# A change to a kernel

A Trainium2 kernel in raw Bass. Each change is traced through the code before it is run; then its result is given, and at the end why.

## The inputs

From the reference program:

~~~python
kernel_name = 'mk_decoder_preln_d2_seqx_r4_7da46f'
~~~

The reference program's inputs, by name, type and shape:

~~~text
x: float32 [2, 1024, 256]
ctx_1024: float32 [2, 154, 256]
mask_BxSxS2_bk1: bool [2, 1024, 154]
L0_attn_Wq: float32 [256, 512]
L0_attn_Wk: float32 [256, 1024]
L0_attn_Wv: float32 [256, 512]
L0_attn_Wb: float32 [256, 8]
L0_attn_Wa: float32 [256, 4]
L0_attn_Wg: float32 [256, 256]
L0_attn_Wo: float32 [256, 256]
L0_attn_A_log: float32 [4]
L0_attn_dt_bias: float32 [4]
L0_attn_wq_conv: float32 [512, 4]
L0_attn_wk_conv: float32 [1024, 4]
L0_attn_wv_conv: float32 [512, 4]
L0_attn_o_norm_weight: float32 [64]
L0_xattn_Wq: float32 [1024, 256]
L0_xattn_bq: float32 [1024]
L0_xattn_Wkv: float32 [2048, 256]
L0_xattn_bkv: float32 [2048]
L0_xattn_Wo: float32 [256, 1024]
L0_xattn_bo: float32 [256]
L0_ffn_Wg: float32 [256, 8]
L0_ffn_W1: float32 [8, 256, 1024]
L0_ffn_b1: float32 [8, 1024]
L0_ffn_W2: float32 [8, 1024, 256]
L0_ffn_b2: float32 [8, 256]
L1_attn_Wqkv: float32 [768, 256]
L1_attn_Wproj: float32 [256, 256]
L1_attn_bproj: float32 [256]
L1_xattn_Wq: float32 [256, 256]
L1_xattn_bq: float32 [256]
L1_xattn_Wk: float32 [256, 256]
L1_xattn_bk: float32 [256]
L1_xattn_Wv: float32 [256, 256]
L1_xattn_bv: float32 [256]
L1_xattn_Wo: float32 [256, 256]
L1_xattn_bo: float32 [256]
L1_ffn_gate_w: float32 [32, 256]
L1_ffn_gate_bias: float32 [32]
L1_ffn_expert_gate: float32 [32, 128, 256]
L1_ffn_expert_up: float32 [32, 128, 256]
L1_ffn_expert_down: float32 [32, 256, 128]
L1_ffn_shared_gate: float32 [256, 256]
L1_ffn_shared_up: float32 [256, 256]
L1_ffn_shared_down: float32 [256, 256]
~~~

## The kernel

This version passes the check below. Parts that the changes do not touch are left out, as marked.

~~~python
from contextlib import ExitStack
import numpy as np
import concourse.bass as bass
from concourse import mybir
F32 = mybir.dt.float32
F32R = mybir.dt.float32r
BF16 = mybir.dt.bfloat16
I32 = mybir.dt.int32
U8 = mybir.dt.uint8
ALU = mybir.AluOpType
ACT = mybir.ActivationFunctionType
AX = mybir.AxisListType.X
P = 128
B, T, D = 2, 1024, 256
NT = B * T // P
TB = T // P
KD = D // P
# ... lines 18 to 21 left out
H, DK, DV, NH, KSZ = 4, 128, 64, 2, 4
R = P // B
CT = R // NH
NC = T // CT
NB = 8
BT_ = T // NB
CB = BT_ // CT
NCH = (H * DK + NH * H * DK + NH * H * DV) // P
LEVELS = [1, 2, 4, 8, 16, 32]
XH, XD = 16, 64
NE0, FF, CAP = 8, 1024, 512
DIGIT = 3
AH, AD, WIN = 16, 16, 128
# ... lines 35 to 39 left out
RW = 292
# ... lines 41 to 68 left out
    at, n = {}, 0
    for k, a in c.items():
        at[k] = (n, a.shape[1])
# ... lines 72 to 84 left out
    def __init__(self, sem, n=0):
        self.sem, self.n, self.at = sem, n, {}
    def mark(self, *step):
        self.n += 1
        self.at[step] = self.n
class Bank:
    def __init__(self, ap, filled, emptied):
        self.ap, self.filled, self.emptied, self.n, self.at = ap, filled, emptied, 0, {}
    def turn(self, *step):
        self.n += 1
        self.at[step] = self.n
# ... lines 96 to 98 left out
    def wait_ge(self, sem, value):
        if value > self.known.get(id(sem), 0):
            self.e.wait_ge(sem, value)
            self.known[id(sem)] = value
    def step(self, instruction):
        self.n += 1
        instruction.then_inc(self.own, 1)
    def settle(self):
        self.wait_ge(self.own, self.n)
def bc(ap, n):
    return ap.unsqueeze(len(ap.shape)).broadcast_to(list(ap.shape) + [n])
def program(nc, a, out, stages="ABCDEF"):
    _, at, _, _ = constant_arrays()
    with ExitStack() as ctx:
        def sem(name):
            return ctx.enter_context(nc.semaphore(name))
# ... lines 115 to 119 left out
        def sb(name, shape, dt=F32, ctx=ctx):
            return ctx.enter_context(nc.sbuf_tensor(name, shape, dt))
# ... lines 122 to 124 left out
        X = sb("X", [P, NT, D])
# ... lines 126 to 133 left out
        wa = sb("wa", [P, 8192])
        XT = sb("XT", [P, KD, B * T])
        ctxT, b_bk, c_wg = sb("ctxT", [P, KD, B * S2]), sb("b_bk", [P, XH * XD // P]), sb("c_wg", [P, KD, 32])
        around_c = ctx.enter_context(ExitStack())
        wb = sb("wb", [P, 8192], ctx=around_c)
        const = lambda k: wide[:, at[k][0]:at[k][0] + at[k][1]]
        ident, ones = const("ident"), const("ones")
# ... lines 141 to 152 left out
        rows = wa[:, 4 * 3 * D:4 * 3 * D + NT * RW].rearrange("p (n d) -> p n d", n=NT)
# ... lines 154 to 157 left out
        def load_constants(y):
            def load_x(i):
                tiles = slice(i * NT // 4, (i + 1) * NT // 4)
# ... lines 161 to 168 left out
        def weight_view(name, w, lo, part=P):
            k, n = a[name].shape[0] // part, a[name].shape[1]
            return w[0:part, lo:lo + k * n].rearrange("p (k n) -> p k n", k=k), lo + k * n
        def by_rows(name, part=P):
# ... lines 173 to 209 left out
        def ln_emptied(e, k, n2):
            e.wait_ge(ln_home[k, n2].emptied, ln_home[k, n2].at["ln", k, n2])
# ... lines 212 to 217 left out
        def ln_dve(v, s):
            what, k, n2 = s
            tiles = (2 * n2, 2 * n2 + 1)
# ... lines 221 to 287 left out
        NTH = NT // 2
# ... lines 289 to 335 left out
        def route_dve(v, s):
# ... lines 337 to 342 left out
            tiles = slice(h * NTH, (h + 1) * NTH)
# ... lines 344 to 429 left out
        xh, xl, wp, parts_of = [], [], [], {}
        whole = lambda part: part.bitcast(F32)
# ... lines 432 to 442 left out
                c.e.activation(xh[i][:, :, :], XT[:, :, i * 4 * P:(i + 1) * 4 * P], ACT.Copy).then_inc(parts_of["x_high"].sem, 1)
# ... lines 444 to 455 left out
        def stage_a(sx):
            t_ = lambda name, shape, dt=F32: sb("a_" + name, shape, dt, ctx=sx)
            wqkv, lo = weight_view("a_wqkv", wa, 0)
# ... lines 459 to 462 left out
            def place(home, *shape):
                w, first = spare[home]
                n = int(np.prod(shape))
                spare[home][1] += n
                assert first + n <= 8192, (home, first + n)
                letters = "abcdef"[:len(shape)]
                return w[:, first:first + n].rearrange(f"p ({' '.join(letters)}) -> p {' '.join(letters)}",
                                                       **dict(zip(letters, shape)))
            convw = t_("convw", [P, NCH, KSZ])
            alog, dtb, onw = t_("alog", [P, H]), t_("dtb", [P, H]), t_("onw", [P, DV])
            w_in = weights_in["A"]
            U4 = [P, NC, H]
# ... lines 475 to 486 stand in the diff
            xx = [place("wa", 2, H, R), place("wa", 2, H, R)]
            y_ = [place("wa", H, R), place("wa", H, R)]
            nt = [place("wa", H, R), place("wa", H, R)]
            vp = [place("wa", H, DV), place("wa", H, DV), place("wa", H, DV)]
            btm = [t_(f"btm{i}", [P, H, CT]) for i in range(3)]
# ... lines 492 to 498 stand in the diff
            kdc = [t_(f"kdc{i}", [P, CB, H]) for i in range(3)]
            svs = [t_(f"sv{i}", [P, CB, H]) for i in range(2)]
            qe = [t_(f"qe{i}", [P, 2, H]) for i in range(3)]
# ... lines 502 to 512 left out
            GT, eGT = t_("GT", [P, B, R]), t_("eGT", [P, B * (R + CT)])
# ... lines 514 to 516 left out
            tiles = list(range(H, 3 * H)) + list(range(H)) + list(range(3 * H, NCH))
            first_acc = kn[1][:].rearrange("p c h d -> p (c h d)").rearrange("p (u b t) -> p u b t", u=8, b=B)
            turns = [(0, i) for i in range(8, 11)] + [(n, i) for n in range(1, NB) for i in range(NCH)]
            def acc_of(n, c):
                i = tiles.index(c)
                return acc[:, turns.index((n, i)) % 3] if (n, i) in turns else first_acc[:, i % 11]
            def before_in_acc(n, c):
                i = tiles.index(c)
                if (n, i) in turns:
# ... lines 526 to 538 stand in the diff
            proj0 = [("proj", 0, q) for q in tiles]
            stats_of = lambda k: [("stat", "A", n2) for n2 in halves[k:k + 1]]
            normed = lambda k: [(what, "A", halves[k]) for what in ("norm", "ln")]
# ... lines 542 to 548 stand in the diff
            order += [("edge", 0), conv0[11]]
            order += [("small", 0)] + silu0[10:12] + [proj0[12], ("decay", 0), proj0[13]]
            def conv_of(t):
                n, q = (t + 7) // 4, (t + 7) % 4
                return [(n, i) for i in tiles[4 * q:4 * q + 4]] if 1 <= n < NB else []
            tapped, active = [], []
            def advance(slot, tile=None):
                fill[slot] += ([("proj",) + tile] if tile else []) + [("conv",) + x for x in tapped] + [("silu",) + x for x in active]
                active[:], tapped[:] = list(tapped), [tile] if tile else []
            for t in range(-2, NC + 4):
                C, A_, B_ = t, t + 1, t + 2
# ... lines 560 to 566 stand in the diff
                else:
# ... lines 568 to 573 stand in the diff
                                          (-4, 4, ("sq", 3)), (-4, 5, ("root",)), (-3, 0, ("small",)), (-3, 5, ("qs",)),
                                          (-3, 2, ("decay",)), (-3, 3, ("grow", 0)), (-2, 3, ("grow", 1)), (-2, 4, ("qn",)),
                                          (-1, 3, ("grow", 2)), (0, 3, ("grow", 3)), (5, 1, ("var",)), (5, 5, ("rvar",)), (7, 3, ("out",))):
# ... lines 577 to 606 left out
            for s in order:
                k, what, i = ("A",) + s, s[0], None
                if what in ("stat", "norm", "ln"):
                    plan_ln(s, banks[halves.index(s[2]) % 2])
                elif what == "proj":
                    j = tiles.index(s[2])
                    i = (2, 3, 4, 7)[j % 4] if s[1] == 0 else (0, 4, 7)[j % 3] if s[1] == 1 and j < 8 else 0
                elif what == "conv":
# ... lines 615 to 622 stand in the diff
                    gate_dve.mark(s[1])
                    if s[1] != 1:
                        gate_act.mark(s[1])
# ... lines 626 to 674 left out
                elif what == "var":
                    for c in (o_var, o_exp):
                        c.mark(s[1])
                elif what == "rvar":
                    o_root.mark(s[1])
                if i is not None:
                    at[s] = banks[i]
                    banks[i].turn(*k)
            last = ("proj", NB - 1, tiles[-1])
            wqkv_used.append((at[last].filled, at[last].at[("A",) + last]))
            x_done["A"] = [(banks[4].emptied, banks[4].n)]
            filled = lambda e, *s: e.wait_ge(at[s].filled, at[s].at[("A",) + s])
            emptied = lambda e, *s: e.wait_ge(at[s].emptied, at[s].at[("A",) + s])
            free = lambda e, *s: e.wait_ge(at[s].emptied, at[s].at[("A",) + s] - 1)
            turn = lambda b, *s: banks[b].at[("A",) + s]
            heads = lambda ap, n=R: ap[:, 0:H * n].rearrange("p (h n) -> p h n", h=H)
            both = lambda b: slice(b * R, (b + 1) * R)
            flat = lambda x: x.rearrange("p h d -> p (h d)")
            block = const("block")
            def sync(y):
                y.e.dma_start(wba, by_rows("a_wba")).then_inc(wba_in, 16)
                y.e.dma_start(convw[:, :, :], a["a_conv"].rearrange("(c p) k -> p c k", p=P)).then_inc(w_in, 16)
                for name, tile in (("a_alog", alog), ("a_dtb", dtb), ("a_onw", onw)):
                    y.e.dma_start(tile[:, :], on_all(name)).then_inc(w_in, 16)
                for name, view in (("a_wqkv", wqkv), ("a_wg", wg), ("a_wo", wo)):
                    y.e.dma_start(view, by_rows(name)).then_inc(w_in, 16)
                emptied(y, "rows")
# ... lines 702 to 708 stand in the diff
                    elif n:
                        y.wait_ge(gate_dve.sem, gate_dve.at[2,])
# ... lines 711 to 721 stand in the diff
                    if what == "ln":
# ... lines 723 to 737 stand in the diff
                        b = at["z", 0]
                        for bb in range(B):
                            ln_emptied(t, "A", s[1] + bb * 4)
# ... lines 741 to 766 left out
                    elif what == "rows":
                        t.wait_ge(gate_dve.sem, gate_dve.at[2,])
                        free(t, *s)
                        t.e.transpose(b.ap[:, 0:P], line(G), ident).then_inc(b.filled, 1)
                    elif what == "kt":
                        _, n, cc = s
# ... lines 773 to 779 stand in the diff
                        t.wait_ge(q_squared.sem, q_squared.at[n,])
                        free(t, *s)
                        for pr in range(2):
                            for h in range(H):
                                i = t.e.matmul(b.ap[:, pr * H + h:pr * H + h + 1], qsq[:, pr, h].rearrange("p b t -> p (b t)"), ones[:, 0:1], start=True, stop=True,
                                               skip_group_check=True)
                        i.then_inc(b.filled, 1)
                    elif what == "vt":
                        c = s[1]
                        n, cc = c // CB, c % CB
                        t.wait_ge(silu_done.sem, silu_done.at[n, NCH - 1])
# ... lines 791 to 794 left out
                    elif what == "kq":
                        c = s[1]
                        n, cc = c // CB, c % CB
                        t.wait_ge(silu_done.sem, silu_done.at[n, H - 1])
# ... lines 799 to 809 stand in the diff
                        c = s[1]
                        emptied(t, "kq", c)
                        free(t, *s)
# ... lines 813 to 825 left out
                    elif what == "X":
                        _, c, l = s
                        free(t, *s)
                        y, xt = y_[c % 2], xx[c % 2][:, 1]
# ... lines 830 to 839 left out
                    elif what == "ks":
                        c = s[1]
                        n, cc = c // CB, c % CB
                        t.wait_ge(grown_ready.sem, grown_ready.at[n, cc])
                        if c:
                            t.wait_ge(banks[5].emptied, turn(5, "su", c - 1))
                            emptied(t, "su", c - 1)
                        else:
                            t.wait_ge(history.sem, 1)
# ... lines 849 to 855 stand in the diff
                        t.wait_ge(o.emptied, turn(7, "o", c // 2) - 1)
# ... lines 857 to 863 stand in the diff
                        emptied(t, "ks", c)
                        emptied(t, "X", c, LV - 1)
                        for h in range(H):
# ... lines 867 to 870 left out
                    elif what == "su":
                        c = s[1]
                        n, cc = c // CB, c % CB
# ... lines 874 to 919 left out
            def vector(v):
                par = const("par")
                for s in order:
                    what, b = s[0], at.get(s)
                    if what in ("stat", "norm"):
                        v.wait_ge(x_in[s[2] // 2], 16)
# ... lines 926 to 938 stand in the diff
                                v.settle()
                        i.then_inc(conv_done.sem, 1)
                    elif what == "gates":
                        beta, zz = z[:, :, 0:2 * H], z[:, :, 2 * H:3 * H]
                        over = lambda x: x[:, :].unsqueeze(1).broadcast_to([P, CP, H])
                        if s[1] == 0:
                            zb = at["z", 0]
                            v.wait_ge(w_in, 112)
# ... lines 947 to 971 left out
                    elif what == "sq" and s[1] == 0 and s[2] < CB - 1:
                        cc = s[2]
# ... lines 974 to 989 left out
                    elif what == "vt":
                        c = s[1]
                        filled(v, *s)
                        v.wait_ge(coef_ready.sem, coef_ready.at[c // CB,])
                        if c > 2:
                            emptied(v, "ks", c - 3)
                        v.e.tensor_tensor(vp[c % 3], heads(b.ap), bc(svs[c // CB % 2][:, c % CB, :], DV), ALU.mult).then_inc(b.emptied, 1)
                    elif what == "kq":
                        c = s[1]
# ... lines 999 to 1008 stand in the diff
                        mask = lambda w: masks[:, 0, w, :].unsqueeze(1).broadcast_to([P, H, R])
                        v.wait_ge(x_start.sem, x_start.at[c,])
                        v.e.copy_predicated(xx[c % 2][:, 1], mask(1), nt[c % 2])
                        filled(v, *s)
                        v.e.copy_predicated(xx[c % 2][:, 0], mask(0), heads(b.ap)).then_inc(b.emptied, 1)
# ... lines 1014 to 1055 left out
                    elif what == "out":
                        n = s[1]
                        xs = X[:].rearrange("p (b n) d -> p b n d", b=B)[:, :, n, :]
                        filled(v, *s)
                        v.e.tensor_tensor(xs, xs, b.ap.rearrange("p (b d) -> p b d", b=B), ALU.add).then_inc(b.emptied, 1)
            def scalar(c):
                for s in order:
                    what, b = s[0], at.get(s)
                    if what == "ln":
                        ln_act(c, s)
# ... lines 1066 to 1089 stand in the diff
                        if n > 1 and j >= 3 * H:
                            filled(c, "vt", CB * (n - 1) - 1)
                        elif n > 1:
                            filled(c, "kq", CB * (n - 1) - 1)
                            c.wait_ge(grown_ready.sem, grown_ready.at[n - 2, CB - 1])
                            c.wait_ge(q_squared.sem, q_squared.at[n - 2,])
                        c.wait_ge(conv_done.sem, conv_done.at[n, j])
# ... lines 1097 to 1106 left out
                    elif what == "gates" and s[1] == 2:
                        b6 = banks[6]
                        c.wait_ge(gate_dve.sem, gate_dve.at[2,])
                        for bb in range(B):
                            i = c.e.activation(GCe[:, :, bb, :].rearrange("p (c e) h -> p e c h", e=2),
                                               b6.ap[:, bb * P:(bb + 1) * P].rearrange("p (e c h) -> p e c h", e=2, h=H), ACT.Exp)
                        i.then_inc(b6.emptied, 1)
                        c.wait_ge(b6.emptied, turn(6, "gates", 1))
                        c.e.activation(eKd[:], eKd[:], ACT.Exp).then_inc(gate_act.sem, 1)
# ... lines 1116 to 1123 stand in the diff
                        _, n, cc = s
                        if n > 1:
                            filled(c, "su", CB * (n - 2) + cc)
                        filled(c, *s)
                        c.e.activation(kn[n % 2][:, cc], heads(b.ap, DK), ACT.Copy).then_inc(b.emptied, 1)
                    elif what == "sq" and (s[1] or s[2] == CB - 1):
                        _, n, cc = s
# ... lines 1131 to 1133 left out
                        if n:
                            c.wait_ge(coef_ready.sem, coef_ready.at[n - 1,])
                        for h in range(H):
                            i = c.e.activation(junk[:, h, :], kn[n % 2][:, cc, h, :], ACT.Square, accum_out=kss[:, cc, h:h + 1])
                        i.then_inc(squared.sem, 1)
                    elif what == "edge":
                        n = s[1]
                        c.wait_ge(shifted.sem, shifted.at[n,])
                        c.e.activation(E[n % 2][:], E[n % 2][:], ACT.Exp).then_inc(decayed.sem, 1)
# ... lines 1143 to 1152 stand in the diff
                        _, ch, l = s
                        filled(c, *s)
                        c.e.activation(y_[ch % 2], heads(b.ap), ACT.Copy).then_inc(b.emptied, 1)
                    elif what == "u":
                        ch = s[1]
                        c.wait_ge(ud_ready.sem, ud_ready.at[ch,])
                        c.e.activation(ut[ch % 2][:], heads(b.ap), ACT.Copy).then_inc(b.emptied, 1)
# ... lines 1160 to 1184 left out
            def gpsimd(g_):
# ... lines 1186 to 1188 left out
                rows = lambda x: x.rearrange("p c h r -> p (c h) r")
                for s in order:
# ... lines 1191 to 1193 left out
                    elif what == "stat" and s[2] >= 4:
                        pairs = lambda x: x.rearrange("p (b n) -> p b n", b=B)[:, :, 2 * s[2] - 8:2 * s[2] - 6]
                        var, r, t = (pairs(rs[:, q, :]) for q in range(3))
                        g_.wait_ge(ln_var.sem, ln_var.at["A", s[2]])
                        g_.step(g_.e.tensor_scalar(var, pairs(mv[:, :, 1]), EPS, None, ALU.add)); g_.settle()
                        g_.step(root(g_, r, var)); g_.settle()
                        newton(g_, r=r, var=var, t=t).then_inc(ln_rstd.sem, 2)
# ... lines 1201 to 1210 stand in the diff
                        if n:
                            g_.wait_ge(coef_ready.sem, coef_ready.at[n - 1,])
                        root(g_, rk[:], kss[:]).then_inc(root_exp.sem, 1)
                    elif what == "var":
                        n = s[1]
                        g_.wait_ge(o_var.sem, o_var.at[n,])
                        if n:
                            g_.wait_ge(o_root.sem, o_root.at[n - 1,])
                        root(g_, ors[:], ovar[:]).then_inc(o_exp.sem, 1)
                    elif what == "small":
                        n = s[1]
                        cs = slice(n * CB, (n + 1) * CB)
                        C = cn[:, n % 2]
# ... lines 1224 to 1233 left out
                    elif what == "shift":
# ... lines 1235 to 1239 left out
                        g_.e.tensor_tensor(e_, e_, const("after").unsqueeze(1).broadcast_to([P, CB * H, R]),
                                           ALU.add).then_inc(shifted.sem, 1)
                    elif what == "decay":
                        n = s[1]
                        e_ = rows(E[n % 2][:])
                        g_.wait_ge(decayed.sem, decayed.at[n,])
                        g_.wait_ge(coef_ready.sem, coef_ready.at[n,])
                        g_.e.tensor_tensor(e_, e_, bc(cn[:, n % 2].rearrange("p c h -> p (c h)"), R), ALU.mult).then_inc(e_ready.sem, 1)
# ... lines 1248 to 1256 stand in the diff
                        if c > 1:
                            filled(g_, "u", c - 2)
                        g_.e.tensor_copy(xx[c % 2].rearrange("p w h r -> p (w h) r"),
                                         block.unsqueeze(1).broadcast_to([P, 2 * H, R])).then_inc(x_start.sem, 1)
                    elif what == "ks":
                        c = s[1]
                        g_.wait_ge(gate_act.sem, gate_act.at[2,])
                        if c:
                            g_.wait_ge(banks[5].emptied, turn(5, "su", c - 1))
# ... lines 1266 to 1276 left out
        def stage_b(sx):
# ... lines 1278 to 1284 left out
            wqh, wql = (t_(n, [P, KD, XH * XD], F32R) for n in ("wqh", "wql"))
# ... lines 1286 to 1288 left out
            XH_, XL_ = ([t_(f"X{n}{i}", [P, KD, QB], F32R) for i in range(2)] for n in "HL")
            whole = lambda part: part.bitcast(F32)
# ... lines 1291 to 1297 left out
            k_in, v_in, q_in = sem("b_keys_in"), sem("b_values_in"), weights_in["B"]
            bq_scaled = sem("b_bq_scaled")
            max_ready, inverted, scaled, biased, w_high, w_low, out_high, x_high = (
# ... lines 1301 to 1374 left out
            last = at["out", NT - 1]
# ... lines 1376 to 1379 left out
            rows = lambda par: slice(par * XD, (par + 1) * XD)
# ... lines 1381 to 1406 left out
            def tensor(t):
                for s in order:
# ... lines 1409 to 1428 left out
                    elif what == "query":
# ... lines 1430 to 1433 left out
                        cols, x = slice(m * P, (m + 1) * P), [part[n2 % 2] for part in (XH_, XL_)]
# ... lines 1435 to 1438 left out
                    elif what == "score":
# ... lines 1440 to 1448 left out
                        for j in range(2):
                            for par in range(2):
                                m, r = 2 * q + j, rows(par)
                                i = t.e.matmul(pair(b[par].ap)[:, j, :], Q[n // 2 % 2][r, m, n % 2 * P:(n % 2 + 1) * P],
                                               KT[r, m, bb * S2:(bb + 1) * S2], start=True, stop=True,
                                               tile_position=(par * XD, 0), skip_group_check=True)
# ... lines 1455 to 1471 left out
                    elif what == "mix":
# ... lines 1473 to 1479 left out
                        for j in range(2):
                            for hf in range(2):
                                for par in range(2):
                                    i = t.e.matmul(b.ap[rows(par), j * P:(j + 1) * P], V[:, n // TB, hf, 4 * q + 2 * j + par, :],
                                                   PT[u % 2][:, par, j, hf, :], start=hf == 0, stop=hf == 1,
                                                   tile_position=(0, par * XD), skip_group_check=True)
# ... lines 1486 to 1611 left out
            def gpsimd(g):
                fence(g, "B")
                for s in order:
# ... lines 1615 to 1626 left out
                    elif s[0] == "bias":
                        n2 = s[1]
                        g.wait_ge(q_in, 64)
                        g.wait_ge(xn_ready.sem, xn_ready.at["B", n2])
                        both = X[:, 2 * n2:2 * n2 + 2, :]
                        g.e.tensor_tensor(both, both, bo[:, :].unsqueeze(1).broadcast_to([P, 2, D]), ALU.add).then_inc(biased.sem, 1)
            return tensor, vector, scalar, gpsimd, sync
        def stage_c(sx):
            t_ = lambda name, shape, dt=F32: sb("c_" + name, shape, dt, ctx=sx)
# ... lines 1636 to 1641 left out
            NU, NW, NR, FH, HW = 4 * NE0, 4, 8, FT // 4, 1024
            raw = [wa[:, i * HW:(i + 1) * HW] for i in range(NR)]
            wp = [t_(f"wp{i}", [P, 2, HW], F32R) for i in range(NW)]
            whole = lambda part: part.bitcast(F32)
# ... lines 1646 to 1649 left out
            S, least, rest = (t_(n, ET) for n in ("S", "least", "rest"))
# ... lines 1651 to 1653 left out
            CUT, MID = 3 * NT // 4, CAP // 2
# ... lines 1655 to 1672 left out
            both = lambda x: x[:].rearrange("p w e n -> p (w e n)")
# ... lines 1674 to 1679 left out
            counted, tied, coded, index_ready, weighed, high_done, split_done, ex_high, used, low_done, hidden, turned, listed, offset = (
# ... lines 1681 to 1756 left out
            def fetch(y, u):
                e_, cols = u // 4, slice(u % 4 * FF // 4, (u % 4 + 1) * FF // 4)
# ... lines 1759 to 1796 left out
            def tensor(t):
                for s in order:
# ... lines 1799 to 1804 left out
                    if what == "down":
# ... lines 1806 to 1808 left out
                        for m in range(SB):
# ... lines 1810 to 1812 left out
                            cols = slice(m * P, (m + 1) * P)
# ... lines 1814 to 1858 left out
                    elif what == "up":
# ... lines 1860 to 1865 left out
                        cols = slice(f % FH * P, (f % FH + 1) * P)
# ... lines 1867 to 1870 left out
            def vector(v):
                fence(v, "C")
                for s in order:
# ... lines 1874 to 1890 left out
                    elif what == "digit":
# ... lines 1892 to 1897 left out
                        for half in range(2):
                            tiles = slice(CUT, NT) if half else slice(0, CUT)
# ... lines 1900 to 1950 left out
                    elif what == "turn":
                        _, e_, m = s
                        v.wait_ge(ex_high.sem, ex_high.at[e_, m])
                        cols = slice(m * P, (m + 2) * P)
# ... lines 1955 to 2746 left out
                        g.wait_ge(xn_ready.sem, xn_ready.at["E", n2])
# ... lines 2748 to 3213 left out
    wide, _, masks, small = constant_arrays()
# ... lines 3215 to 3221 left out
    cols = lambda v: v.reshape(-1, P).T
# ... lines 3223 to 3263 left out
~~~

## The check

Each version is built for the chip and then run in the instruction-level simulator with its race detector on. The run must end, and the outputs must be finite and agree with the reference within bounds. A version can fail by a data race, a semaphore race, a deadlock, NaN or inf, wrong values, a read of memory that it has not written, or a refusal by the build. The simulator fills memory that was never written with NaN and refuses most reads of bytes that still belong to an earlier tile. The race detector takes semaphore waits and drains, with what follows from them, as order. Queue order serves between TensorE's matmuls and transposes, except in the row-tile case below; on another engine it does not order a compute instruction's write after an earlier compute instruction's read, whatever the distance. It also counts as data races, when nothing orders them, two engines on one PSUM bank and 32-partition quadrant, reads included; two matmuls from different row tiles of one tiling mode into one bank and quadrant; and two Pool instructions in which different Q7 cores both read or both write the same 16 partitions, the cores being counted from each operand's start partition. A wait on an engine's compute instruction covers its earlier compute instructions. Most reads of SBUF or PSUM bytes last written under another tensor's name are refused, padding included.

## Change 1, to the kernel above

~~~diff
--- before.py
+++ after.py
@@ -475,12 +475,20 @@
             nbt, G, eKd = t_("nbt", U4), t_("G", U4), t_("eKd", U4)
             GCe = t_("GCe", [P, NC, B, H])
             line = lambda x: x[:].rearrange("p c h -> p (c h)")
-            praw = t_("praw", [P, NCH, B, BT_ + KSZ - 1])
+            wqh, wql = (t_(n, [P, KD, NCH * P], F32R) for n in ("wqh", "wql"))
+            xh, xl = (t_(n, [P, KD, B, BT_], F32R) for n in ("xh", "xl"))
+            whole = lambda part: part.bitcast(F32)
+            NPR = 8
+            praw, past = t_("praw", [P, NPR, B, BT_ + KSZ - 1]), t_("past", [P, NCH, B, KSZ - 1])
             acc = t_("acc", [P, 3, B, BT_])
-            KQ = [place("wb", CB, H, B * (R + CT)), t_("KQ1", [P, CB, H, B * (R + CT)])]
-            KQg = [place("wb", CB, H, B * (R + CT)), t_("KQg1", [P, CB, H, B * (R + CT)])]
-            keys = lambda x, cc, h, b: x[:, cc, h, b * R:(b + 1) * R]
-            asks = lambda x, cc, h, b: x[:, cc, h, B * R + b * CT:B * R + (b + 1) * CT]
+            KQ = [place("wb", CB, H, B * (R + CT)) for _ in range(2)]
+            KQg = wa[:, 0:CB * H * B * (R + CT)].rearrange("p (c h r) -> p c h r", c=CB, h=H)
+            qsq = wa[:, CB * H * B * (R + CT):KD * NCH * P].rearrange("p (a h b t) -> p a h b t", a=2, h=H, b=B)
+            all_keys = slice(CT, CT + B * R)
+            keys = lambda x, cc, h, b: x[:, cc, h, CT + b * R:CT + (b + 1) * R]
+            asks = lambda x, cc, h, b: x[:, cc, h, b * (CT + B * R):b * (CT + B * R) + CT]
+            keys_asks = lambda x, cc, h, b: x[:, cc, h, b * (CT + R):(b + 1) * (CT + R)]
+            ends = lambda ap: ap.rearrange("p u (x t) -> p u x t", t=CT)[:, :, 0:2 * B + 2:2 * B + 1]
             Vv = [place("wb", NH, CB, B, R), place("wb", NH, CB, B, R)]
             E = [t_(f"E{i}", [P, CB, H, R]) for i in range(2)]
             kn = [t_(f"kn{i}", [P, CB, H, DK]) for i in range(2)]
@@ -492,7 +500,6 @@
             wr, ud = t_("wr", [P, H, DV]), t_("ud", [P, H, DV])
             ut = [t_(f"ut{i}", [P, H, DV]) for i in range(2)]
             S, Sd = t_("S", [P, B, H, DV]), t_("Sd", [P, B, H, DV])
-            qsq = t_("qsq", [P, 2, H, B, 2 * CT])
             junk = t_("junk", [P, H, DK], BF16)
             kss, rk, rt, sv = (t_(n, [P, CB, H]) for n in ("kss", "rk", "rt", "sv"))
             cn = t_("cn", [P, 2, CB, H])
@@ -526,13 +533,15 @@
                     k = turns.index((n, i)) - 3
                     return (turns[k][0], tiles[turns[k][1]]) if k >= 0 else None
                 return (n, tiles[i - 11]) if i >= 11 else None
-            names = ("gate_dve", "gate_act", "history", "conv_done", "silu_done", "squared", "root_in",
+            in_turn = lambda i: (i // NCH, tiles[i % NCH])
+            row_of = lambda c: tiles.index(c) % NPR
+            names = ("w_high", "w_low", "x_high", "x_low", "gate_dve", "gate_act", "history", "conv_done", "silu_done", "squared", "root_in",
                      "root_exp", "coef_ready", "shifted", "decayed", "e_ready", "grown_ready", "q_squared", "x_start", "ud_ready",
                      "sd_ready", "o_var", "o_exp", "o_root", "weighed", "gated")
             c_ = {n: Count(sem("a_" + n)) for n in names}
-            (gate_dve, gate_act, history, conv_done, silu_done, squared, root_in, root_exp, coef_ready, shifted, decayed, e_ready, grown_ready, q_squared, x_start, ud_ready, sd_ready, o_var, o_exp, o_root, weighed, gated) = (c_[n] for n in names)
+            (w_high, w_low, x_high, x_low, gate_dve, gate_act, history, conv_done, silu_done, squared, root_in, root_exp, coef_ready, shifted, decayed, e_ready, grown_ready, q_squared, x_start, ud_ready, sd_ready, o_var, o_exp, o_root, weighed, gated) = (c_[n] for n in names)
             rows_out, wba_in = sem("a_rows_out"), sem("a_wba_in")
-            decays_in, grown_in = [sem(f"a_decays_in{i}") for i in range(2)], [sem(f"a_grown_in{i}") for i in range(2)]
+            decays_in, grown_in = [sem(f"a_decays_in{i}") for i in range(2)], [sem(f"a_grown_in{i}") for i in range(CB)]
             conv0 = [("conv", 0, q) for q in tiles]
             silu0 = [("silu", 0, q) for q in tiles]
             halves = [0, 4, 1, 5, 2, 6, 3, 7]
@@ -542,7 +551,8 @@
             order = stats_of(0) + stats_of(1) + normed(0)
             for k in range(1, 8):
                 order += (stats_of(k + 1) + stats_of(k + 2)) * (k % 2) + normed(k) + [("z", k // 2)] * (k % 2)
-            order += [("gates", 0)] + proj0[0:4] + [("gates", 1)] + conv0[0:2] + proj0[4:6] + [("gates", 2), ("rows",), conv0[2], proj0[6]]
+                order += [("ws", q) for q in {3: tiles[0:2], 5: tiles[2:4], 7: tiles[4:6]}.get(k, [])]
+            order += [("xs", 0), ("gates", 0)] + [("ws", q) for q in tiles[6:16]] + proj0[0:4] + [("gates", 1)] + conv0[0:2] + proj0[4:6] + [("gates", 2), ("rows",), conv0[2], proj0[6]]
             order += [conv0[3], proj0[7]] + silu0[0:2] + [conv0[4], proj0[8], conv0[5]] + silu0[2:4] + [conv0[6], proj0[9], conv0[7]]
             order += silu0[4:8] + [conv0[8], ("kt", 0, 0), ("kt", 0, 1), conv0[9], ("sq", 0, 0), ("shift", 0), ("kt", 0, 2), ("sq", 0, 1)]
             order += [("kt", 0, 3), ("sq", 0, 2), ("sq", 0, 3), ("root", 0), proj0[10], silu0[8], proj0[11], silu0[9], conv0[10]]
@@ -560,7 +570,7 @@
                 fill = [[] for _ in range(6)]
                 if t == -2:
                     fill[0] += [conv0[12], proj0[14], conv0[13]] + silu0[12:13]
-                    fill[1] += [conv0[14], proj0[15]] + silu0[13:14]
+                    fill[1] += [conv0[14], proj0[15], ("xs", 1)] + silu0[13:14]
                     fill[2] += [conv0[15]] + silu0[14:16]
                     for k in range(8):
                         advance(2 + k // 2, (conv_of(-3) + conv_of(-2))[k])
@@ -568,6 +578,8 @@
                     for k in range(4):
                         advance(k, conv_of(t)[k] if conv_of(t) else None)
                     advance(4)
+                    if conv_of(t) and (t + 7) % 4 == 3 and (t + 7) // 4 + 1 < NB:
+                        fill[4] += [("xs", (t + 7) // 4 + 1)]
                     advance(5)
                 for first, slot, step in ((-6, 3, ("shift",)), (-5, 5, ("edge",)), (-5, 1, ("kt", 0)), (-5, 2, ("sq", 0)), (-5, 3, ("kt", 1)),
                                           (-5, 4, ("sq", 1)), (-4, 1, ("kt", 2)), (-4, 2, ("sq", 2)), (-4, 3, ("kt", 3)),
@@ -615,8 +627,15 @@
                     conv_done.mark(*s[1:])
                 elif what == "silu":
                     silu_done.mark(*s[1:])
-                    if s[1] < NB - 1:
-                        history.mark(s[1] + 1, s[2])
+                    after = s[1] * NCH + tiles.index(s[2]) + NPR
+                    if after < NB * NCH:
+                        history.mark(*in_turn(after))
+                elif what == "ws":
+                    w_high.mark(s[1])
+                    w_low.mark(s[1])
+                elif what == "xs":
+                    x_high.mark(s[1])
+                    x_low.mark(s[1])
                 elif what == "z":
                     i = 5 if s[1] == 0 else None
                 elif what == "gates":
@@ -702,7 +721,7 @@
                 y.e.dma_start(decays, GT[:, :, :]).then_inc(rows_out, 16)
                 y.e.dma_start(grown, eGT[:, :]).then_inc(rows_out, 16)
                 y.wait_ge(rows_out, 32)
-                for n in range(NB):
+                def fetch_decays(n):
                     part = slice(n * CB * H, (n + 1) * CB * H)
                     if n > 1:
                         emptied(y, "kq", CB * (n - 1) - 1)
@@ -711,11 +730,20 @@
                     for b in range(B):
                         y.e.dma_start(E[n % 2][both(b)].rearrange("p c h r -> p (c h) r"),
                                       decays[part, b, :].unsqueeze(0).broadcast_to([R, CB * H, R])).then_inc(decays_in[n % 2], 16)
-                    if n > 1:
-                        filled(y, "su", CB * (n - 1) - 1)
-                    y.e.dma_start(KQg[n % 2].rearrange("p c h r -> p (c h r)"),
+                def fetch_growth(c):
+                    part = slice(c * H, (c + 1) * H)
+                    if c >= CB:
+                        filled(y, "su", c - CB)
+                    y.e.dma_start(KQg[:, c % CB].rearrange("p h r -> p (h r)"),
                                   grown[part].rearrange("u r -> (u r)").unsqueeze(0)
-                                  .broadcast_to([P, CB * H * B * (R + CT)])).then_inc(grown_in[n % 2], 16)
+                                  .broadcast_to([P, H * B * (R + CT)])).then_inc(grown_in[c % CB], 16)
+                for n in range(2):
+                    fetch_decays(n)
+                y.wait_ge(w_low.sem, w_low.n)
+                for c in range(NC):
+                    if c % CB == 2 and c // CB + 1 in range(2, NB):
+                        fetch_decays(c // CB + 1)
+                    fetch_growth(c)
             def tensor(t):
                 for s in order:
                     what, b = s[0], at.get(s)
@@ -723,15 +751,14 @@
                         ln_pe(t, s)
                     elif what == "proj":
                         _, n, c = s
-                        t.wait_ge(w_in, 112)
-                        for bb in range(B):
-                            n2 = (bb * TB + n) // 2
-                            ln_emptied(t, "A", n2)
+                        t.wait_ge(w_low.sem, w_low.at[c,])
+                        t.wait_ge(x_low.sem, x_low.at[n,])
                         free(t, *s)
+                        cols = slice(c * P, (c + 1) * P)
                         for j in range(KD):
-                            xt = XT[:, j, :].rearrange("p (b t) -> p b t", b=B)[:, :, n * BT_:(n + 1) * BT_]
-                            i = t.e.matmul(b.ap[:, 0:B * BT_].rearrange("p (b t) -> p b t", b=B), wqkv[:, j, c * P:(c + 1) * P], xt,
-                                           start=j == 0, stop=j == KD - 1, skip_group_check=True)
+                            for m, (w_, x_) in enumerate(((wql, xh), (wqh, xl), (wqh, xh))):
+                                i = t.e.matmul(b.ap[:, 0:B * BT_], w_[:, j, cols], x_[:, j].rearrange("p b t -> p (b t)"),
+                                               start=(j, m) == (0, 0), stop=(j, m) == (KD - 1, 2), skip_group_check=True)
                         i.then_inc(b.filled, 1)
                     elif what == "z":
                         t.wait_ge(wba_in, 16)
@@ -773,7 +800,7 @@
                         t.wait_ge(silu_done.sem, silu_done.at[n, 3 * H - 1])
                         free(t, *s)
                         for h in range(H):
-                            i = t.e.transpose(heads(b.ap, DK)[:, h, :], KQ[n % 2][:, cc, h, 0:B * R], ident)
+                            i = t.e.transpose(heads(b.ap, DK)[:, h, :], KQ[n % 2][:, cc, h, all_keys], ident)
                         i.then_inc(b.filled, 1)
                     elif what == "qn":
                         n = s[1]
@@ -799,11 +826,8 @@
                         free(t, *s)
                         for h in range(H):
                             for bb in range(B):
-                                t.e.matmul(heads(b.ap)[both(bb), h, :], keys(KQ[n % 2], cc, h, bb), keys(KQ[n % 2], cc, h, bb),
-                                           start=True, stop=True, tile_position=(0, bb * R), skip_group_check=True)
-                            for bb in range(B):
-                                i = t.e.matmul(heads(b.ap[:, H * R:], CT)[both(bb), h, :], keys(KQ[n % 2], cc, h, bb),
-                                               asks(KQ[n % 2], cc, h, bb), start=True, stop=True, tile_position=(0, bb * R),
+                                i = t.e.matmul(heads(b.ap, P)[both(bb), h, bb * CT:bb * CT + CT + R], keys(KQ[n % 2], cc, h, bb),
+                                               keys_asks(KQ[n % 2], cc, h, bb), start=True, stop=True, tile_position=(0, bb * R),
                                                skip_group_check=True)
                         i.then_inc(b.filled, 1)
                     elif what == "xi":
@@ -849,7 +873,7 @@
                         free(t, *s)
                         for h in range(H):
                             for bb in range(B):
-                                i = t.e.matmul(heads(b.ap)[both(bb), h, :], keys(KQg[n % 2], cc, h, bb), S[:, bb, h, :],
+                                i = t.e.matmul(heads(b.ap)[both(bb), h, :], keys(KQg, cc, h, bb), S[:, bb, h, :],
                                                start=True, stop=True, tile_position=(0, bb * R), skip_group_check=True)
                         i.then_inc(b.filled, 1)
                         o = banks[7]
@@ -857,7 +881,7 @@
                         for h in range(H):
                             for bb in range(B):
                                 first = bb * R + c % 2 * CT
-                                t.e.matmul(heads(o.ap)[first:first + CT, h, :], asks(KQg[n % 2], cc, h, bb), S[:, bb, h, :],
+                                t.e.matmul(heads(o.ap)[first:first + CT, h, :], asks(KQg, cc, h, bb), S[:, bb, h, :],
                                            start=h == 0, stop=False, tile_position=(0, first), skip_group_check=True)
                     elif what == "u":
                         c = s[1]
@@ -926,13 +950,24 @@
                         ln_dve(v, s)
                         continue
                     fence(v, "A")
-                    if what == "conv":
+                    if what == "xs":
+                        n = s[1]
+                        v.wait_ge(x_high.sem, x_high.at[n,])
+                        xt = XT[:].rearrange("p k (b t) -> p k b t", b=B)[:, :, :, n * BT_:(n + 1) * BT_]
+                        for k in range(KD):
+                            i = v.e.tensor_tensor(xl[:, k], xt[:, k], whole(xh[:, k]), ALU.subtract)
+                            if k == 0:
+                                v.step(i)
+                        i.then_inc(x_low.sem, 1)
+                        v.settle()
+                    elif what == "conv":
                         _, n, c = s
                         A_ = acc_of(n, c)
                         v.wait_ge(w_in, 112)
+                        v.wait_ge(history.sem, history.at[n, c] if n * NCH + tiles.index(c) >= NPR else 1)
                         emptied(v, "proj", n, c)
                         for j in range(KSZ - 1):
-                            i = v.e.scalar_tensor_tensor(A_, praw[:, c, :, j:j + BT_], convw[:, c, j:j + 1], A_,
+                            i = v.e.scalar_tensor_tensor(A_, praw[:, row_of(c), :, j:j + BT_], convw[:, c, j:j + 1], A_,
                                                          ALU.mult, ALU.add)
                             if j < KSZ - 2:
                                 v.step(i)
@@ -999,10 +1034,14 @@
                         n, cc = c // CB, c % CB
                         v.wait_ge(e_ready.sem, e_ready.at[n,])
                         filled(v, *s)
-                        v.e.tensor_tensor(nt[c % 2], heads(b.ap), E[n % 2][:, cc], ALU.mult)
-                        v.e.tensor_tensor(btm[c % 3][:], heads(b.ap[:, H * R:], CT),
-                                          E[n % 2][:, cc].rearrange("p h (t i) -> p h i t", i=NH)[:, :, 1, :],
-                                          ALU.mult).then_inc(b.emptied, 1)
+                        v.e.tensor_tensor(nt[c % 2], heads(b.ap, P)[:, :, CT:CT + R], E[n % 2][:, cc], ALU.mult)
+                        for bb in range(B):
+                            i = v.e.tensor_tensor(btm[c % 3][both(bb)], heads(b.ap, P)[both(bb), :, bb * (P - CT):bb * (P - CT) + CT],
+                                                  E[n % 2][both(bb), cc].rearrange("p h (t i) -> p h i t", i=NH)[:, :, 1, :], ALU.mult)
+                            if bb == 0:
+                                v.step(i)
+                        i.then_inc(b.emptied, 1)
+                        v.settle()
                         emptied(v, *s)
                     elif what == "xi":
                         c = s[1]
@@ -1066,24 +1105,39 @@
                         continue
                     if what in ("stat", "norm", "z"):
                         continue
+                    if what == "ws":
+                        cols = slice(s[1] * P, (s[1] + 1) * P)
+                        c.wait_ge(w_in, 112)
+                        c.e.activation(wqh[:, :, cols], wqkv[:, :, cols], ACT.Copy).then_inc(w_high.sem, 1)
+                        continue
+                    if what == "xs":
+                        n = s[1]
+                        for bb in range(B):
+                            ln_emptied(c, "A", (bb * TB + n) // 2)
+                        if n:
+                            filled(c, "proj", n - 1, tiles[-1])
+                        xt = XT[:].rearrange("p k (b t) -> p k b t", b=B)[:, :, :, n * BT_:(n + 1) * BT_]
+                        c.e.activation(xh[:, 0], xt[:, 0], ACT.Copy)
+                        c.e.activation(xh[:, 1], xt[:, 1], ACT.Copy).then_inc(x_high.sem, 1)
+                        continue
                     fence(c, "A")
                     if what == "proj":
                         _, n, j = s
                         c.wait_ge(w_in, 112)
-                        c.wait_ge(history.sem, history.at[n, j] if n else 1)
+                        c.wait_ge(history.sem, history.at[n, j] if n * NCH + tiles.index(j) >= NPR else 1)
                         if before_in_acc(n, j):
                             c.wait_ge(silu_done.sem, silu_done.at[before_in_acc(n, j)])
                         filled(c, *s)
                         new = b.ap[:, 0:B * BT_].rearrange("p (b t) -> p b t", b=B)
-                        c.e.activation(praw[:, j, :, KSZ - 1:], new, ACT.Copy)
+                        c.e.activation(praw[:, row_of(j), :, KSZ - 1:], new, ACT.Copy)
                         c.e.activation(acc_of(n, j), new, ACT.Copy, scale=convw[:, j, KSZ - 1:KSZ]).then_inc(b.emptied, 1)
                     elif what == "silu":
                         _, n, j = s
                         acc_ = acc_of(n, j).rearrange("p b (c t) -> p c b t", c=CB)
                         if j < H:
-                            dst = KQ[n % 2][:, :, j, B * R:].rearrange("p c (b t) -> p c b t", b=B)
+                            dst = ends(KQ[n % 2][:, :, j, :])
                         elif j < H + NH * H:
-                            dst = KQ[n % 2][:, :, (j - H) % H, 0:B * R].rearrange("p c (b t i) -> p c b t i", b=B, i=NH)[:, :, :, :, (j - H) // H]
+                            dst = KQ[n % 2][:, :, (j - H) % H, all_keys].rearrange("p c (b t i) -> p c b t i", b=B, i=NH)[:, :, :, :, (j - H) // H]
                         else:
                             q = j - H - NH * H
                             dst = Vv[n % 2][:, q % 2].rearrange("p c b (t i) -> p c b t i", i=NH)[:, :, :, :, q // 2]
@@ -1116,8 +1170,8 @@
                     elif what == "rows":
                         filled(c, *s)
                         gr = b.ap[:, 0:P].rearrange("p (b r) -> p b r", b=B)
-                        c.e.activation(eGT[:, 0:B * R], b.ap[:, 0:P], ACT.Exp)
-                        c.e.activation(eGT[:, B * R:].rearrange("p (b t) -> p b t", b=B),
+                        c.e.activation(eGT[:, all_keys], b.ap[:, 0:P], ACT.Exp)
+                        c.e.activation(ends(eGT[:, :].unsqueeze(1))[:, 0],
                                        gr.rearrange("p b (t i) -> p b i t", i=NH)[:, :, 0, :], ACT.Exp)
                         c.e.activation(GT[:, :, :], gr, ACT.Copy).then_inc(b.emptied, 1)
                     elif what == "kt":
@@ -1143,10 +1197,11 @@
                     elif what == "qs":
                         n = s[1]
                         c.wait_ge(silu_done.sem, silu_done.at[n, H - 1])
+                        c.wait_ge(w_low.sem, w_low.n)
                         if n:
                             filled(c, "qn", n - 1)
                         for cc in range(CB):
-                            q = KQ[n % 2][:, cc, :, B * R:].rearrange("p h (b t) -> p h b t", b=B)
+                            q = ends(KQ[n % 2][:, cc, :, :])
                             i = c.e.activation(qsq[:, cc // 2, :, :, cc % 2 * CT:(cc % 2 + 1) * CT], q, ACT.Square)
                         i.then_inc(q_squared.sem, 1)
                     elif what == "Y":
@@ -1201,10 +1256,22 @@
                     if what in ("stat", "norm", "ln", "z"):
                         continue
                     g_.wait_ge(w_in, 112)
-                    if what == "silu" and s[1] < NB - 1:
+                    if what == "ws":
+                        cols = slice(s[1] * P, (s[1] + 1) * P)
+                        g_.wait_ge(w_high.sem, w_high.at[s[1],])
+                        g_.e.tensor_tensor(wql[:, :, cols], wqkv[:, :, cols], whole(wqh[:, :, cols]), ALU.subtract).then_inc(w_low.sem, 1)
+                    elif what == "silu":
                         _, n, c = s
-                        g_.wait_ge(conv_done.sem, conv_done.at[n, c])
-                        g_.e.tensor_copy(praw[:, c, :, 0:KSZ - 1], praw[:, c, :, BT_:BT_ + KSZ - 1]).then_inc(history.sem, 1)
+                        after = n * NCH + tiles.index(c) + NPR
+                        if after < NB * NCH:
+                            n_, c_ = in_turn(after)
+                            g_.wait_ge(conv_done.sem, conv_done.at[n, c])
+                            i = g_.e.tensor_copy(past[:, c], praw[:, row_of(c), :, BT_:BT_ + KSZ - 1])
+                            if n_:
+                                g_.step(i)
+                                g_.settle()
+                                i = g_.e.tensor_copy(praw[:, row_of(c), :, 0:KSZ - 1], past[:, c_])
+                            i.then_inc(history.sem, 1)
                     elif what == "root":
                         n = s[1]
                         g_.wait_ge(root_in.sem, root_in.at[n,])
@@ -1248,9 +1315,9 @@
                     elif what == "grow":
                         _, n, cc = s
                         view = lambda x: x[:, cc].rearrange("p h r -> p (h r)")
-                        g_.wait_ge(grown_in[n % 2], 16 * (n // 2 + 1))
+                        g_.wait_ge(grown_in[cc], 16 * (n + 1))
                         g_.wait_ge(silu_done.sem, silu_done.at[n, H - 1])
-                        g_.e.tensor_tensor(view(KQg[n % 2]), view(KQg[n % 2]), view(KQ[n % 2]),
+                        g_.e.tensor_tensor(view(KQg), view(KQg), view(KQ[n % 2]),
                                            ALU.mult).then_inc(grown_ready.sem, 1)
                     elif what == "xi":
                         c = s[1]
~~~

### Trace

1. Hunks in order.
   - Buffers: F32R `wqh/wql`, `xh/xl`; `praw` shrinks to 8 rows, with `past` added; `KQ` becomes two `wb` tiles. One `KQg` and `qsq` are views of `wa`. The key/ask column layout changes.
   - Separate `qsq` is removed.
   - `in_turn`, `row_of`, four split semaphores, `grown_in` per `cc`.
   - Order: `ws`, `xs` steps.
   - Plan: history is marked 8 turns ahead.
   - `sync`: decays per block, growth per chunk.
   - PE: three-term `proj`, `kt`, merged `kq`, `ks`/`o` from `KQg`.
   - DVE: `xs`, `conv`, `kq`.
   - ACT: `ws`, `xs`, `proj`, `silu`, `rows`, `qs`.
   - Pool: `ws`, `silu`, `grow`.

2. Sizes. R=64, CT=32, CB=4, NC=32, NCH=16. `KQ` is 4·4·192=3072 columns; two make 6144, and two `Vv` of 1024 bring `wb` to 8192, which meets the assert exactly. `KQg` is `wa[0:3072]` and `qsq` is `wa[3072:4096]`, 2·4·2·64=1024. Together they cover the bytes of `wqkv`. Bytes per partition: removed 12288+12288+4096+16768=45440; added 8384+384+32768+4096=45632. Growth is 192 B and the total cannot be formed.

3. Column layout. Per head: asks0 0:32, keys0 32:96, keys1 96:160, asks1 160:192. `keys_asks` gives 0:96 and 96:192. Outputs sit at 0:96 for b=0 and 32:128 for b=1, so keys are at 32:96 in both, and asks at 0:32 and 96:128. DVE reads `CT:CT+R` and `bb*(P-CT)`, i.e. 0 and 96. `ends` picks 32-blocks 0 and 5. `eGT` uses the same layout, so `grown` matches. The values agree. Four heads of 128 fp32 fill 2 KiB, one bank. Each product uses `start=True, stop=True`, so cleared bits lose no partial sum.

4. Split weights. Does Pool read `wqh` too soon? ACT increments `w_high`, Pool waits `w_high.at[s[1],]` and increments `w_low`, and PE waits `w_low.at[c,]`. The order lists tiles 0:6 and then 6:16, sixteen in all. Both operands of each matmul are F32R and the accumulation runs from (0,0) to (1,2). This chain is ordered.

5. `xs`. ACT for n=1 waits `filled(c, "proj", n - 1, tiles[-1])` before rewriting `xh`; DVE waits `x_high` before `xl`, so PE's old reads are covered for both. `xs 1` stands after `proj0[15]`; `xs 2` comes at t=0 in slot 4, after the last n=1 projection in slot 3; proj(2,0) starts at t=1. The ring does not cycle.

6. Eight-row `praw`. Turn 8 uses row 0: ACT waits `history.at`, incremented by Pool's copy after `conv_done` of turn 0. That covers DVE's reads and Pool's tail read. For turn 16, Pool at silu 8 reads `past` of turn 0; its own `settle` after a later step covers that earlier copy. Rewriting `past` at turn 16 follows the read at turn 8, with settles at turns 9 to 15 between. At block 0, turn 8 needs leading columns of zero: no printed line writes them after the initial fill, which is in the left-out lines, so nothing shows them spoiled. The order has silu 0 and 1 before proj 8, and silu 12 before turn 20. In the last block, `after < NB * NCH` stops the marks and the copies together.

7. `sync` loop. Growth 0–3 issue after `w_low.n` = 16, so ACT's and Pool's reads of `wqkv` are done. Growth 4 waits su 0; the PE queue puts ks 0 before su 0, so slot 0's reads are over. Grow(1,0) runs at t=1, after su 0 at t=0. Decays 2 is issued at c=6, after growth 5 has waited for su 1; shift 2 is at t=2. `grown_in[cc]` reaches 16·(n+1), one DMA in flight per slot. No cycle appears.

8. `qsq` over `wqkv`. ACT's `qs` has `c.wait_ge(w_low.sem, w_low.n)` and, for n>0, `filled(c, "qn", n - 1)`. The start is guarded.

9. What guards the end of these `wa` bytes? The printed unchanged lines are `last = ("proj", NB - 1, tiles[-1])` and `wqkv_used.append((at[last].filled, ...))`. The list publishes the point after which `wa[0:4096]` may be refilled. Before the change, the last reader was that projection. Now its bytes are read long after it.

10. Numbers: `conv_of(t)` gives n=7, q=3 at t=24, so the published point falls there. Grow(7,0) is at t=25, grow(7,3) at t=28, and ks 28 to 31 read `keys(KQg, cc, h, bb)` and `asks(KQg, ...)` at t=28 to 31. `sync` ends with `fetch_growth(31)`, which waits only su 27; that DMA itself writes slot 3, with no later wait by `sync`. Even in queue order on `sync`, a following load into `wa` would therefore precede the reads of ks 28–31. DMAs through one queue are not ordered with each other either, as the Trainium skill's DMA page says. The new projection reads `wqh/wql`, so `wqkv_used` no longer describes any read of those bytes.

11. The consumer of `wqkv_used` is in left-out lines; its exact target is not visible. The name and tuple are a release for loads over `wqkv`, and `x_done["A"]` is published separately for the end of the stage. A consumer that also waited on `x_done` would hide the fault; no printed line says it does.

12. DVE `kq`. `nt` has no step of its own, but the later step and `settle` cover it. The `btm` halves start at partitions 0 and 64, each with one PSUM and one SBUF input on the same start, so no cross-quadrant SBUF pair arises. XT is later rewritten only from updated X, after the last `xs`.

13. Weighing: layout, split, ring and fetch order hold. The stale release is the one fault, structural and not a matter of distance: the next stage's weight DMA into `wa` is likely to meet Pool's and PE's late `KQg` accesses and growth DMAs unordered. The race detector would be expected to report it before wrong values matter. A pass remains possible if the hidden consumer waits for more.

Verdict before the run: it fails with a data race (chance of passing: 35 in 100).

### Result

The version failed with a data race.

~~~text
RaceCondition: Single-core race (core 0)
WRITE(wa) without proper synchronization with prior op WRITE(wa) which is Pool instruction #478, but this WRITE is only synchronized with Pool instructions through #477. The current op is SDMA packets on HWDGE queue of SP (qSPDynamicHW) engines 0,1,2,3,4,5,6,7,8,9,10,11,12,13,14,15 (#68 on engine 0).
Prior Instruction I-36920 :  PL TensorTensor wait:S[a_grown_in1]>=128 out=[dt.float32@wa_set+768:[[8192, 128], [1, 768]]] in=[dt.float32@wa_set+768:[[8192, 128], [1, 768]], dt.float32@wb_set+3840:[[8192, 128], [1, 768]]] op=AluOpType.mult  update:S[a_grown_ready]++1
Current Instruction I-39033 :  SP DMACopy wait:S[bank0_filled]>=111 out=[dt.float32@wa_set:[[8192, 128], [1024, 2], [1, 1024]]] in=[dt.float32@in_b_wk_set:[[1024, 128], [131072, 2], [1, 1024]]] queue=qSPDynamicHW mode=Copy oob_is_err=True cce_op=AluOpType.bypass single_packet=False ant_dge_precooked=True  update:S[b_keys_in]+=16
~~~

## Trying a fix

Steps 9 and 10 found it. `a_grown_in1>=128` is Pool's grow(7,1) on slot 1 (`wa_set+768`); the SP load of `in_b_wk_set` over `wa` waits only `bank0_filled>=111`, the release at the last projection. The release must follow every `KQg` and `qsq` access.

~~~diff
--- before.py
+++ after.py
@@ -700,5 +700,5 @@
                     at[s] = banks[i]
                     banks[i].turn(*k)
-            last = ("proj", NB - 1, tiles[-1])
+            last = ("u", NC - 1)
             wqkv_used.append((at[last].filled, at[last].at[("A",) + last]))
             x_done["A"] = [(banks[4].emptied, banks[4].n)]
~~~

The `u` product of chunk 31 waits for `emptied(t, "ks", c)`, so it follows the last `keys` and `asks` reads on PE; those follow grow(7,3) through `grown_ready`, and its growth DMA. `qn` of block 7 precedes it too. No buffer or count is added. A cycle is unlikely, since `sync` has issued its last growth fetch. The remaining risk is a hidden release of `wb`, whose second half now holds `KQ[1]`, or wrong values behind the race. Chance of passing: 77 in 100.

The patched version passed the check.

The run confirms the later release; the patched version was not run on a chip. It cures the fault: the load waits for PE's `u` of chunk 31, behind the last `KQg` reads. The wait for `emptied(t, "ks", c)` that the forecast names covers only the `keys` products: the `asks` products stand after the increment of `b.filled`, and `u` follows them by PE's queue order. The lines that raise the count of `u`, and those that read `wqkv_used`, are left out; that they serve the patch rests on the passing run. It gives up the load's overlap with the last chunks. The forecast's `wb`, "whose second half now holds `KQ[1]`", is wrong: `KQ[1]` fills columns 3072 to 6143 of 8192. The hidden release of `wb` was a guess; the check found nothing.

## Why change 1 failed

The rule comes from the message: a write must be ordered after earlier accesses of the same bytes. Before the change `wa[0:4096]` held only `wqkv` in this stage, whose last printed reader was the last projection, so that release was enough. `KQg` then lay in `wb` and in `KQg1`, and `qsq` in a tensor of its own.

On a chip the load could land on grown keys before use: the overview page calls unsynchronised access to the same memory a real hazard. Not run there.

The trace in hindsight. The forecast was right. Steps 9 and 10 decided it, and recounted they hold: the published point falls at t=24, the grow steps of block 7 at t=25 to 28.

Step 11 left open whether the hidden consumer of `wqkv_used` waited for more. The message settles that: the load's own wait is on `bank0_filled`, and its order falls short of the multiply. Step 6 rests on the left-out initial fill of `praw`, and step 12's remark on `XT` on left-out layer-norm lines. The patched version keeps both and the check found nothing there.

To carry over. When a change places a new buffer in bytes that a published release point hands to a later stage, check that the later stage's writes are ordered, by that point or by another wait, after the new buffer's last access as well as the old one's.
